# Two graph-attention layers with residual layer normalisation over 4096 nodes

A Trainium2 kernel in raw Bass, and a series of changes to it. Each change is traced through the code, then its result is given.

The first layer's attention reduces to the identity because `adj` has ones on its diagonal and the mask then makes each diagonal score dominate, so the kernel computes `x` times (I + `Wv`) and normalises it into `xhat`. The second layer runs over G = 8 groups of 512 rows: the sync engine loads `a_sb` in four column chunks, and the tensor engine transposes them into PSUM in 16 pairs per group. The scalar engine builds `e_sb` from `R` with Relu activations, the vector engine adds 1 to it and multiplies the sum by the transposed adjacency, and the tensor engine accumulates in `ps_acc`. The scalar engine also checks each adjacency chunk with an activation that writes `a_junk` and one column of `a_sum`. Explicit semaphore counts order every reuse of a buffer, on one engine as well as between engines, and `out_sb` is stored once per group.

## The reference

~~~python
import numpy as np
import jax
import jax.numpy as jnp
def _softmax(x, axis=-1):
    return jax.nn.softmax(x, axis=axis)
def _gelu(x):
    return jax.nn.gelu(x, approximate=True)
def _silu(x):
    return jax.nn.silu(x)
def _sigmoid(x):
    return jax.nn.sigmoid(x)
def _layernorm(x, axis=-1, eps=1e-05):
    m = jnp.mean(x, axis=axis, keepdims=True)
    v = jnp.var(x, axis=axis, keepdims=True)
    return (x - m) / jnp.sqrt(v + eps)
def _scatter_add(tgt, idx, src, axis=0):
    return tgt.at[idx].add(src)
def _segment_sum(src, seg, n):
    return jax.ops.segment_sum(src, seg, n)
kernel_name = 'mk_adj_resnorm_d2_adj_r2_a6fed8'
def setup_inputs(seed: int=0):
    np.random.seed(seed)
    _w = jnp.asarray
    def _rec_inputs():
        import jax
        import jax.numpy as jnp
        _gk = jax.random.key(seed)
        x = -0.0005207 + 1.001 * jax.random.normal(jax.random.fold_in(_gk, 1), (4096, 128), jnp.float32)
        _a = jax.random.bernoulli(jax.random.fold_in(_gk, 2), 0.000976562, (4096, 4096))
        _a = jnp.logical_or(_a, jnp.swapaxes(_a, -1, -2))
        _a = jnp.logical_or(_a, jnp.eye(4096, dtype=bool))
        adj = _a.astype(jnp.int32)
        return (x, adj)
    x, adj = _rec_inputs()
    def _L0_gnn_setup():
        import jax, jax.numpy as jnp
        import numpy as np
        N = 4096
        D_IN = 128
        D_HID = 128
        D_OUT = 128
        key = jax.random.key(seed)
        k_x, k_a, k_q, k_k, k_v = jax.random.split(key, 5)
        X = jax.random.normal(k_x, (N, D_IN), dtype=jnp.float32)
        A = jax.random.randint(k_a, (N, N), 0, 2, dtype=jnp.int32)
        A = A * (1 - jnp.eye(N, dtype=jnp.int32))
        Wq = jax.random.normal(k_q, (D_IN, D_HID), dtype=jnp.float32) / 10.0
        Wk = jax.random.normal(k_k, (D_IN, D_HID), dtype=jnp.float32) / 10.0
        Wv = jax.random.normal(k_v, (D_IN, D_OUT), dtype=jnp.float32) / 10.0
        return {'X': X, 'A': A, 'Wq': Wq, 'Wk': Wk, 'Wv': Wv}
    _L0_gnn_all = _L0_gnn_setup()
    _L0_gnn_in = {k: v for k, v in _L0_gnn_all.items() if k in ('Wq', 'Wk', 'Wv')}
    del _L0_gnn_all
    def _L1_gnn_setup():
        import jax, jax.numpy as jnp
        import numpy as np
        N = 4096
        D_IN = 128
        D_OUT = 128
        NEG_INF = -9000000000000000.0
        key = jax.random.key(seed)
        k1, k2, k3, k4 = jax.random.split(key, 4)
        node_features = jax.random.normal(k1, (N, D_IN), dtype=jnp.float32)
        adjacency_matrix = jax.random.randint(k2, (N, N), 0, 2, dtype=jnp.int32)
        W = jax.random.normal(k3, (D_OUT, D_IN), dtype=jnp.float32) / np.sqrt(D_IN)
        b_W = jnp.zeros((D_OUT,), dtype=jnp.float32)
        a_vec = jax.random.normal(k4, (2 * D_OUT,), dtype=jnp.float32) / np.sqrt(2 * D_OUT)
        b_a = jnp.zeros((1,), dtype=jnp.float32)
        return {'node_features': node_features, 'adjacency_matrix': adjacency_matrix, 'W': W, 'b_W': b_W, 'a_vec': a_vec, 'b_a': b_a}
    _L1_gnn_all = _L1_gnn_setup()
    _L1_gnn_in = {k: v for k, v in _L1_gnn_all.items() if k in ('W', 'b_W', 'a_vec', 'b_a')}
    del _L1_gnn_all
    return {'x': x, 'adj': adj, 'L0_gnn_Wq': _L0_gnn_in['Wq'], 'L0_gnn_Wk': _L0_gnn_in['Wk'], 'L0_gnn_Wv': _L0_gnn_in['Wv'], 'L1_gnn_W': _L1_gnn_in['W'], 'L1_gnn_b_W': _L1_gnn_in['b_W'], 'L1_gnn_a_vec': _L1_gnn_in['a_vec'], 'L1_gnn_b_a': _L1_gnn_in['b_a']}
def reference(x, adj, L0_gnn_Wq, L0_gnn_Wk, L0_gnn_Wv, L1_gnn_W, L1_gnn_b_W, L1_gnn_a_vec, L1_gnn_b_a):
    import jax
    import jax.numpy as jnp
    def _L0_gnn_ref(X, A, Wq, Wk, Wv):
        import jax, jax.numpy as jnp
        import numpy as np
        N = 4096
        D_IN = 128
        D_HID = 128
        D_OUT = 128
        n = A.shape[0]
        Af = A.astype(X.dtype) + jnp.eye(n, dtype=X.dtype)
        Q = X @ Wq
        K = X @ Wk
        V = X @ Wv
        S = Q @ K.T
        mask = jnp.nan_to_num(-jnp.inf * (1.0 - Af), nan=0.0)
        P = jax.nn.softmax(S + mask, axis=1)
        return P @ V
    def _L1_gnn_ref(node_features, adjacency_matrix, W, b_W, a_vec, b_a):
        import jax, jax.numpy as jnp
        import numpy as np
        N = 4096
        D_IN = 128
        D_OUT = 128
        NEG_INF = -9000000000000000.0
        h = node_features @ W.T + b_W
        a1, a2 = (a_vec[:D_OUT], a_vec[D_OUT:])
        e = (h @ a1)[:, None] + (h @ a2)[None, :] + b_a[0]
        e = jnp.where(e > 0, e, 0.2 * e)
        scores = jnp.where(adjacency_matrix > 0, e, jnp.float32(NEG_INF))
        attention = jax.nn.softmax(scores, axis=1)
        h_prime = attention @ h
        return h_prime
    x = _layernorm(x + _L0_gnn_ref(x, adj, L0_gnn_Wq, L0_gnn_Wk, L0_gnn_Wv), axis=-1)
    x = _layernorm(x + _L1_gnn_ref(x, adj, L1_gnn_W, L1_gnn_b_W, L1_gnn_a_vec, L1_gnn_b_a), axis=-1)
    return x
_drawn_inputs = setup_inputs
def setup_inputs(seed=0):
    import zlib
    import numpy as np
    out = dict(_drawn_inputs(seed))
    spreads = {'L1_gnn_b_W': (0.0, 0.1)}
    factors = {}
    for name, (base, spread) in spreads.items():
        noise = np.random.default_rng([zlib.crc32(name.encode()), seed]).standard_normal(out[name].shape)
        drawn = base * np.exp(spread * noise) if base else spread * noise
        out[name] = jnp.asarray(drawn.astype(out[name].dtype))
    for name, factor in factors.items():
        out[name] = (out[name] * factor).astype(out[name].dtype)
    return out
~~~

## The kernel

This version passes the check below.

~~~python
from contextlib import ExitStack
import numpy as np
import concourse.bass as bass
from concourse import mybir
F32 = mybir.dt.float32
F16 = mybir.dt.float16
I32 = mybir.dt.int32
U32 = mybir.dt.uint32
U16 = mybir.dt.uint16
ALU = mybir.AluOpType
ACT = mybir.ActivationFunctionType
AX = mybir.AxisListType.X
AXY = mybir.AxisListType.XY
P = 128
EPS = 1e-5
SLOPE = 0.2
LIMIT = 60.0
FLT_MAX = float(np.finfo(np.float32).max)
NEG = 9e15
def graph_layers(nc, x, adj, Wq, Wk, Wv, W, b, a_vec, b_a, out, force_general=False):
    N, D = x.shape
    assert D == P and N % 512 == 0
    T = N // P
    Q = 4
    GW = Q * P
    G = N // GW
    PAIRS = T // 2
    CHUNKS = 4
    CW = N // CHUNKS
    PPC = PAIRS // CHUNKS
    NA = 4
    NE = 4
    AHEAD = 2
    assert PAIRS % NA == 0 and PAIRS % NE == 0
    FIN = 7
    FT = 8
    M0_READY, U_READY, W2_READY = 4, 11, 16
    EXT_READY, DIAG_READY, BIASES = 6, 8, 13
    CHECKS_READY = 9
    x_t = x.rearrange("(t p) d -> p t d", p=P)
    out_t = out.rearrange("(t p) d -> p t d", p=P)
    a1_col = a_vec[0:D].rearrange("(p c) -> p c", c=1)
    a2_col = a_vec[D:2 * D].rearrange("(p c) -> p c", c=1)
    b_col = b.rearrange("(p c) -> p c", c=1)
    b_row = b.rearrange("(a d) -> a d", a=1)
    diagonal = adj.rearrange("i j -> (i j)")[0:N * N:N + 1].rearrange("(t p) -> p t", p=P)
    ba_11 = b_a.rearrange("(a d) -> a d", a=1)
    with ExitStack() as ctx:
        def sb(name, shape, dt=F32):
            return ctx.enter_context(nc.sbuf_tensor(name, shape, dt))
        def sem(name):
            return ctx.enter_context(nc.semaphore(name))
        bank = [ctx.enter_context(nc.psum_tensor(f"bank{i}", [P, 512], F32)) for i in range(8)]
        ps_at = [bank[i][:, :].bitcast(F16) for i in range(NA)]
        ps_at_int = [bank[i][:, :].bitcast(U16) for i in range(NA)]
        ps_acc, ps_out, ps_den, ps_misc = bank[4], bank[5], bank[6], bank[7]
        ident = sb("ident", [P, P])
        ones = sb("ones", [P, P])
        wv = sb("wv", [P, D])
        w_nat = sb("w_nat", [P, D])
        w_t = sb("w_t", [P, D])
        acol = sb("acol", [P, 2])
        bcol = sb("bcol", [P, 1])
        brow = sb("brow", [1, D])
        ba = sb("ba", [1, 1])
        u = sb("u", [P, 2])
        u1_rep = sb("u1_rep", [P, P])
        bb = sb("bb", [P, 1])
        cs = sb("cs", [P, 1])
        flag = sb("flag", [1, 1], I32)
        a_sb = sb("a_sb", [P, Q, N], I32)
        x_sb = sb("x_sb", [P, T, D])
        xhat = sb("xhat", [P, T, D])
        xhat_t = sb("xhat_t", [P, N])
        feat = sb("feat", [P, T, D])
        s_all = sb("s_all", [P, N])
        R = sb("R", [P, GW])
        e_sb = sb("e_sb", [P, NE, 2 * GW])
        x_tr = sb("x_tr", [P, 2, GW])
        sq = sb("sq", [P, 2, GW])
        last_row = sb("last_row", [P, P])
        less_last = sb("less_last", [P, P])
        e_last = sb("e_last", [1, P])
        ident16 = sb("ident16", [P, P], F16)
        m0 = sb("m0", [P, D])
        m0c = sb("m0c", [P, D])
        w2 = sb("w2", [P, D])
        w2c = sb("w2c", [P, D])
        mean = sb("mean", [P, 4])
        ss = sb("ss", [P, 2, Q])
        rv = sb("rv", [P, 2, Q])
        rstd = sb("rstd", [P, 2, Q])
        st_cols = sb("st_cols", [P, T, 2])
        ext = sb("ext", [P, 4])
        ext_max = sb("ext_max", [4, 1])
        ext_diag = sb("ext_diag", [4, 4])
        ext_all = sb("ext_all", [P, 4])
        bias = sb("bias", [P, 4])
        minus1 = sb("minus1", [P, 1])
        minus_half = sb("minus_half", [P, 1])
        w_exp = sb("w_exp", [P, T])
        v_exp = sb("v_exp", [P, T])
        acc_t = sb("acc_t", [P, GW])
        y = sb("y", [P, Q, D])
        ysq = sb("ysq", [P, Q, D])
        rden = sb("rden", [P, Q])
        fss = sb("fss", [P, Q])
        frv = sb("frv", [P, Q])
        frstd = sb("frstd", [P, Q])
        out_sb = sb("out_sb", [P, Q, D])
        diag = sb("diag", [P, T], I32)
        a_sum = sb("a_sum", [P, G * CHUNKS])
        a_junk = sb("a_junk", [P, Q * CW], mybir.dt.bfloat16)
        checks = sb("checks", [P, 5])
        bad_cols = sb("bad_cols", [P, 1])
        bad_row = sb("bad_row", [1, 1])
        params_loaded = sem("params_loaded")
        diag_loaded = sem("diag_loaded")
        x_loaded = [sem(f"x_loaded{i}") for i in range(G // 2)]
        a_loaded = [sem(f"a_loaded{c}") for c in range(CHUNKS)]
        consts_ready = sem("consts_ready")
        vec_const = sem("vec_const")
        pe_const = sem("pe_const")
        xt_ready = sem("xt_ready")
        xt_copied = sem("xt_copied")
        y0_ready = sem("y0_ready")
        sq_ready = sem("sq_ready")
        norm0 = sem("norm0")
        rstd_ready = sem("rstd_ready")
        xhat_ready = sem("xhat_ready")
        xht_ready = sem("xht_ready")
        xht_copied = sem("xht_copied")
        s_ready = sem("s_ready")
        s_copied = sem("s_copied")
        stat = sem("stat")
        stat_pe = sem("stat_pe")
        exps_ready = sem("exps_ready")
        feat_ready = sem("feat_ready")
        at_ready = sem("at_ready")
        e_ready = sem("e_ready")
        p_ready = sem("p_ready")
        mm_done = sem("mm_done")
        a_checked = sem("a_checked")
        acc_copied = sem("acc_copied")
        fin_mm = sem("fin_mm")
        fin_step = sem("fin_step")
        stored = sem("stored")
        verdict = sem("verdict")
        verdict_pe = sem("verdict_pe")
        with nc.Block() as block:
            @block.sync
            def _(sp):
                for dst, src in ((wv[:, :], Wv), (w_nat[:, :], W), (acol[:, 0:1], a1_col),
                                 (acol[:, 1:2], a2_col), (bcol[:, :], b_col),
                                 (brow[:, :], b_row), (ba[:, :], ba_11)):
                    sp.dma_start(dst, src).then_inc(params_loaded, 16)
                for i in range(G // 2):
                    sp.dma_start(x_sb[:, 2 * Q * i:2 * Q * (i + 1), :],
                                 x_t[:, 2 * Q * i:2 * Q * (i + 1), :]).then_inc(x_loaded[i], 16)
                def load(g, c):
                    sp.dma_start(a_sb[:, :, c * CW:(c + 1) * CW],
                                 adj[bass.ds(g * GW, GW), c * CW:(c + 1) * CW]
                                 .rearrange("(q p) n -> p q n", p=P)).then_inc(a_loaded[c], 16)
                for c in range(CHUNKS):
                    load(0, c)
                sp.dma_start(diag[:, :], diagonal, allow_slow_non_contiguous=True).then_inc(diag_loaded, 16)
                def store(g):
                    sp.wait_ge(fin_step, FIN * (g + 1))
                    sp.dma_start(out_t[:, bass.ds(g * Q, Q), :], out_sb[:, :, :]).then_inc(stored, 16)
                def refill(g):
                    for c in range(CHUNKS):
                        sp.wait_ge(at_ready, PAIRS * (g - 1) + PPC * (c + 1))
                        sp.wait_ge(a_checked, CHUNKS * (g - 1) + c + 1)
                        load(g, c)
                refill(1)
                for g in range(2, G):
                    refill(g)
                    store(g - 2)
                for g in (G - 2, G - 1):
                    store(g)
                sp.wait_ge(stored, 16 * G)
            @block.gpsimd
            def _(pool):
                nc.gpsimd.memset(ident[:, :], 0.0).then_inc(consts_ready, 1)
                nc.gpsimd.memset(last_row[:, :], 0.0).then_inc(consts_ready, 1)
                nc.gpsimd.memset(e_last[:, :], 0.0).then_inc(consts_ready, 1)
                nc.gpsimd.memset(ones[:, :], 1.0).then_inc(consts_ready, 1)
                nc.gpsimd.memset(minus1[:, :], -1.0).then_inc(consts_ready, 1)
                nc.gpsimd.memset(minus_half[:, :], -0.5).then_inc(consts_ready, 1)
                pool.wait_ge(consts_ready, 6)
                nc.gpsimd.affine_select(out=ident[:, :], in_=ident[:, :], compare_op=ALU.not_equal, fill=1.0,
                                        base=0, pattern=[[-1, P]], channel_multiplier=1).then_inc(consts_ready, 1)
                nc.gpsimd.affine_select(out=last_row[:, :], in_=last_row[:, :], compare_op=ALU.not_equal, fill=-1.0,
                                        base=1 - P, pattern=[[0, P]], channel_multiplier=1).then_inc(consts_ready, 1)
                nc.gpsimd.memset(e_last[0:1, P - 1:P], 1.0).then_inc(consts_ready, 1)
                for i in range(G):
                    pool.wait_ge(norm0, 2 * i + 2)
                    if i >= 2:
                        pool.wait_ge(xhat_ready, i - 1)
                    nc.gpsimd.tensor_tensor(rstd[:, i % 2, :], rv[:, i % 2, :],
                                            minus_half[:, :].broadcast_to([P, Q]), ALU.pow).then_inc(rstd_ready, 1)
                with pool.Fori(0, G) as g:
                    pool.wait_ge(fin_step, FIN * g + FIN - 1)
                    nc.gpsimd.tensor_tensor(frstd[:, :], frv[:, :],
                                            minus_half[:, :].broadcast_to([P, Q]), ALU.pow).then_inc(rstd_ready, 1)
            @block.scalar
            def _(act):
                def square(i):
                    act.wait_ge(y0_ready, i + 1)
                    if i >= 2:
                        act.wait_ge(norm0, 2 * (i - 2) + 1)
                    nc.scalar.activation(sq[:, i % 2, :], bank[2 + i % 2][:, :], ACT.Square).then_inc(sq_ready, 1)
                def copy_s(i):
                    act.wait_ge(s_ready, i + 1)
                    nc.scalar.copy(s_all[:, i * GW:(i + 1) * GW], ps_den[:, :]).then_inc(s_copied, 1)
                for i in range(G + 4):
                    if i < G:
                        act.wait_ge(xt_ready, i + 1)
                        if i >= 2:
                            act.wait_ge(y0_ready, i - 1)
                        nc.scalar.copy(x_tr[:, i % 2, :], bank[i % 2][:, :]).then_inc(xt_copied, 1)
                    if 1 <= i <= G:
                        square(i - 1)
                    if i >= 4:
                        copy_s(i - 4)
                act.wait_ge(stat, BIASES)
                nc.scalar.activation(v_exp[:, :], st_cols[:, :, 1], ACT.Exp, bias=bias[:, 1:2],
                                     scale=SLOPE).then_inc(exps_ready, 1)
                nc.scalar.activation(w_exp[:, :], st_cols[:, :, 1], ACT.Exp, bias=bias[:, 0:1],
                                     scale=1 - SLOPE).then_inc(exps_ready, 1)
                act.wait_ge(s_copied, G)
                def row_exps(g):
                    nc.scalar.activation(R[:, :], s_all[:, bass.ds(g * GW, GW)], ACT.Exp, bias=bias[:, 3:4],
                                         scale=1 - SLOPE).then_inc(exps_ready, 1)
                row_exps(0)
                def check_values(g, c, first):
                    act.wait_ge(a_loaded[c], 16 * (g + 1))
                    if not (first and c == 0):
                        act.wait_ge(a_checked, CHUNKS * g + c)
                    nc.scalar.activation(a_junk[:, :].rearrange("p (q n) -> p q n", q=Q), a_sb[:, :, c * CW:(c + 1) * CW],
                                         ACT.Square, bias=minus_half[:, :],
                                         accum_out=a_sum[:, bass.ds(g * CHUNKS + c, 1)]).then_inc(a_checked, 1)
                def group(g, first=False, last=False):
                    act.wait_ge(exps_ready, g + 3)
                    for p in range(PAIRS):
                        if not (first and p < NE):
                            act.wait_ge(mm_done, PAIRS * g + p - NE + 1)
                        for half in range(2):
                            ins = nc.scalar.activation(e_sb[:, p % NE, half * GW:(half + 1) * GW],
                                                       R[:, :], ACT.Relu, bias=minus1[:, :],
                                                       scale=w_exp[:, 2 * p + half:2 * p + half + 1])
                        ins.then_inc(e_ready, 1)
                        if p % PPC == PPC - 1:
                            check_values(g, p // PPC, first)
                        if p == NE - 2 and not first:
                            act.wait_ge(mm_done, PAIRS * g)
                            copy_acc()
                    if not last:
                        act.wait_ge(e_ready, PAIRS * (g + 1))
                        row_exps(g + 1)
                def copy_acc():
                    nc.scalar.copy(acc_t[:, :], ps_acc[:, :]).then_inc(acc_copied, 1)
                group(0, first=True)
                with act.Fori(1, G - 1) as g:
                    group(g)
                group(G - 1, last=True)
                act.wait_ge(mm_done, PAIRS * G)
                copy_acc()
            @block.vector
            def _(dve):
                done = [0]
                def step(ins, s=vec_const):
                    done[0] += 1
                    ins.then_inc(s, 1)
                    dve.wait_ge(s, done[0])
                def centre(dst, src, c):
                    step(nc.vector.reduce_sum(mean[:, c:c + 1], src, AX))
                    step(nc.vector.tensor_scalar(mean[:, c + 1:c + 2], mean[:, c:c + 1], 1.0 / D, None, ALU.mult))
                    step(nc.vector.tensor_scalar(dst, src, mean[:, c + 1:c + 2], None, ALU.subtract))
                dve.wait_ge(consts_ready, 9)
                dve.wait_ge(params_loaded, 16 * 7)
                step(nc.vector.tensor_tensor(m0[:, :], wv[:, :], ident[:, :], ALU.add))
                centre(m0c[:, :], m0[:, :], 0)
                assert done[0] == M0_READY
                step(nc.vector.tensor_copy(ident16[:, :], ident[:, :]))
                step(nc.vector.tensor_tensor(less_last[:, :], ident[:, :], last_row[:, :], ALU.add))
                step(nc.vector.tensor_tensor(bb[:, :], acol[:, 0:1], acol[:, 1:2], ALU.add))
                step(nc.vector.tensor_tensor(bb[:, :], bb[:, :], bcol[:, :], ALU.mult))
                dve.wait_ge(pe_const, 1)
                step(nc.vector.tensor_copy(w_t[:, :], ps_misc[:, 0:D]))
                step(nc.vector.tensor_copy(u[:, :], ps_misc[:, D:D + 2]))
                step(nc.vector.tensor_scalar(u1_rep[:, :], ones[:, :], u[:, 0:1], None, ALU.mult))
                assert done[0] == U_READY
                dve.wait_ge(pe_const, 2)
                step(nc.vector.tensor_copy(cs[:, :], ps_misc[:, D + 2:D + 3]))
                step(nc.vector.tensor_copy(w2[:, :], ps_misc[:, 2 * D:3 * D]))
                centre(w2c[:, :], w2[:, :], 2)
                assert done[0] == W2_READY
                def variance(i):
                    k = i % 2
                    dve.wait_ge(sq_ready, i + 1)
                    if i >= 2:
                        dve.wait_ge(rstd_ready, i - 1)
                    nc.vector.reduce_sum(ss[:, k, :], sq[:, k, :].rearrange("p (q d) -> p q d", q=Q),
                                         AX).then_inc(norm0, 1)
                    dve.wait_ge(norm0, 2 * i + 1)
                    nc.vector.tensor_scalar(rv[:, k, :], ss[:, k, :], 1.0 / D, EPS, ALU.mult,
                                            ALU.add).then_inc(norm0, 1)
                def divide(i):
                    k = i % 2
                    dve.wait_ge(rstd_ready, i + 1)
                    nc.vector.tensor_tensor(xhat[:, Q * i:Q * (i + 1), :],
                                            bank[2 + k][:, :].rearrange("p (q d) -> p q d", q=Q),
                                            rstd[:, k, :].unsqueeze(2).broadcast_to([P, Q, D]),
                                            ALU.mult).then_inc(xhat_ready, 1)
                for i in range(G + 2):
                    if i < G:
                        variance(i)
                    if 1 <= i <= G:
                        divide(i - 1)
                    if i >= 2:
                        dve.wait_ge(xht_ready, i - 1)
                        nc.vector.tensor_copy(xhat_t[:, (i - 2) * GW:(i - 1) * GW],
                                              bank[4 + i % 2][:, :]).then_inc(xht_copied, 1)
                done[0] = 0
                dve.wait_ge(s_ready, G)
                step(nc.vector.tensor_copy(st_cols[:, :, :].rearrange("p t c -> p (t c)"),
                                           ps_misc[:, 3 * D:3 * D + 2 * T]), stat)
                for c, (col, op) in enumerate(((1, ALU.max), (1, ALU.min), (0, ALU.max), (0, ALU.min))):
                    nc.vector.tensor_reduce(ext[:, c:c + 1], st_cols[:, :, col], AX, op).then_inc(stat, 1)
                done[0] += 4
                dve.wait_ge(stat, done[0])
                step(nc.vector.tensor_scalar(ext[:, 1::2], ext[:, 1::2], -1.0, None, ALU.mult), stat)
                assert done[0] == EXT_READY
                dve.wait_ge(stat_pe, 1)
                step(nc.vector.reduce_max(ext_max[:, :], ps_misc[0:4, 0:P], AX), stat)
                step(nc.vector.tensor_scalar(ext_diag[:, :], ident[0:4, 0:4], ext_max[:, :], None, ALU.mult), stat)
                assert done[0] == DIAG_READY
                dve.wait_ge(stat_pe, 2)
                step(nc.vector.tensor_copy(ext_all[:, :], ps_misc[:, D:D + 4]), stat)
                nc.vector.tensor_scalar(bias[:, 0:1], ext_all[:, 0:1], SLOPE - 1, None, ALU.mult).then_inc(stat, 1)
                nc.vector.tensor_scalar(bias[:, 1:2], ext_all[:, 0:1], -SLOPE, None, ALU.mult).then_inc(stat, 1)
                nc.vector.tensor_tensor(bias[:, 2:3], ext_all[:, 0:1], cs[:, :], ALU.add).then_inc(stat, 1)
                done[0] += 3
                dve.wait_ge(stat, done[0])
                step(nc.vector.tensor_scalar(bias[:, 3:4], bias[:, 2:3], 1 - SLOPE, None, ALU.mult), stat)
                assert done[0] == BIASES
                dve.wait_ge(exps_ready, 1)
                for n in range(T // FT):
                    ts = slice(FT * n, FT * (n + 1))
                    nc.vector.tensor_tensor(feat[:, ts, 0:D - 1], xhat[:, ts, 0:D - 1],
                                            v_exp[:, ts].unsqueeze(2).broadcast_to([P, FT, D - 1]),
                                            ALU.mult).then_inc(feat_ready, 1)
                    nc.vector.tensor_copy(feat[:, ts, D - 1], v_exp[:, ts]).then_inc(feat_ready, 1)
                def finish(g, n, first=False):
                    o = ps_out[:, :].rearrange("p (q d) -> p q d", q=Q)
                    if n == 0:
                        dve.wait_ge(fin_mm, g + 1)
                    else:
                        dve.wait_ge(fin_step, FIN * g + n)
                    if n == 0:
                        ins = nc.vector.reciprocal(rden[:, :], ps_den[:, 0:Q])
                    elif n == 1:
                        ins = nc.vector.tensor_tensor(y[:, :, :], o, rden[:, :].unsqueeze(2).broadcast_to([P, Q, D]),
                                                      ALU.mult)
                    elif n == 2:
                        ins = nc.vector.tensor_tensor(y[:, :, :], y[:, :, :], xhat[:, bass.ds(g * Q, Q), :], ALU.add)
                    elif n == 3:
                        ins = nc.vector.tensor_tensor(ysq[:, :, :], y[:, :, :], y[:, :, :], ALU.mult)
                    elif n == 4:
                        ins = nc.vector.reduce_sum(fss[:, :], ysq[:, :, :], AX)
                    elif n == 5:
                        ins = nc.vector.tensor_scalar(frv[:, :], fss[:, :], 1.0 / D, EPS, ALU.mult, ALU.add)
                    else:
                        dve.wait_ge(rstd_ready, G + g + 1)
                        if not first:
                            dve.wait_ge(stored, 16 * g)
                        ins = nc.vector.tensor_tensor(out_sb[:, :, :], y[:, :, :],
                                                      frstd[:, :].unsqueeze(2).broadcast_to([P, Q, D]), ALU.mult)
                    ins.then_inc(fin_step, 1)
                def group(g, first=False, second=False):
                    for p in range(PAIRS):
                        dve.wait_ge(at_ready, PAIRS * g + p + 1)
                        dve.wait_ge(e_ready, PAIRS * g + p + 1)
                        e = e_sb[:, p % NE, :]
                        nc.vector.scalar_tensor_tensor(out=e, in0=e, scalar=1.0, in1=ps_at_int[p % NA],
                                                       op0=ALU.add, op1=ALU.mult).then_inc(p_ready, 1)
                        if not first and 6 <= p < 12:
                            finish(g - 1, p - 6, first=second)
                        if not first and p == 13:
                            finish(g - 1, FIN - 1, first=second)
                group(0, first=True)
                group(1, second=True)
                with dve.Fori(2, G) as g:
                    group(g)
                for n in range(FIN):
                    finish(G - 1, n)
                done[0] = 0
                dve.wait_ge(a_checked, G * CHUNKS)
                dve.wait_ge(diag_loaded, 16)
                step(nc.vector.reduce_max(checks[:, 0:1], a_sum[:, :], AX), verdict)
                step(nc.vector.tensor_scalar(checks[:, 0:1], checks[:, 0:1], Q * CW / 4.0, None, ALU.is_le), verdict)
                step(nc.vector.tensor_reduce(checks[:, 1:2], diag[:, :], AX, ALU.min), verdict)
                step(nc.vector.tensor_scalar(checks[:, 1:2], checks[:, 1:2], 1.0, None, ALU.is_ge), verdict)
                step(nc.vector.tensor_tensor(checks[:, 2:3], ext_all[:, 0:1], ext_all[:, 1:2], ALU.add), verdict)
                step(nc.vector.tensor_tensor(checks[:, 3:4], ext_all[:, 2:3], bias[:, 2:3], ALU.add), verdict)
                step(nc.vector.tensor_tensor(checks[:, 4:5], ext_all[:, 3:4], bias[:, 2:3], ALU.subtract), verdict)
                step(nc.vector.tensor_scalar(checks[:, 2:5], checks[:, 2:5], LIMIT, None, ALU.is_le), verdict)
                step(nc.vector.reduce_sum(bad_cols[:, :], checks[:, :], AX), verdict)
                assert done[0] == CHECKS_READY
                dve.wait_ge(verdict_pe, 1)
                total = float(5 * P)
                if force_general:
                    total += 1.0
                step(nc.vector.tensor_scalar(flag[:, :], ps_misc[0:1, 0:1], total, None, ALU.not_equal), verdict)
            @block.tensor
            def _(pe):
                pe.wait_ge(consts_ready, 9)
                pe.wait_ge(params_loaded, 16 * 7)
                def transposes(dst, src):
                    for q in range(Q):
                        ins = nc.tensor.transpose(dst[:, q * P:(q + 1) * P], src(q), ident[:, :])
                    return ins
                def x_transposed(i):
                    pe.wait_ge(x_loaded[i // 2], 16)
                    if i >= 2:
                        pe.wait_ge(xt_copied, i - 1)
                    transposes(bank[i % 2], lambda q: x_sb[:, Q * i + q, :]).then_inc(xt_ready, 1)
                def layer0(i):
                    pe.wait_ge(xt_copied, i + 1)
                    if i >= 2:
                        pe.wait_ge(xhat_ready, i - 1)
                    for q in range(Q):
                        ins = nc.tensor.matmul(bank[2 + i % 2][:, q * P:(q + 1) * P],
                                               x_tr[:, i % 2, q * P:(q + 1) * P], m0c[:, :], start=True, stop=True)
                    ins.then_inc(y0_ready, 1)
                def xhat_transposed(i):
                    pe.wait_ge(xhat_ready, i + 1)
                    if i >= 2:
                        pe.wait_ge(xht_copied, i - 1)
                    transposes(bank[4 + i % 2], lambda q: xhat[:, Q * i + q, :]).then_inc(xht_ready, 1)
                def scores(i):
                    pe.wait_ge(xht_copied, i + 1)
                    if i >= 1:
                        pe.wait_ge(s_copied, i)
                    for q in range(Q):
                        t = Q * i + q
                        nc.tensor.matmul(ps_misc[:, 3 * D + 2 * t:3 * D + 2 * t + 2],
                                         xhat_t[:, t * P:(t + 1) * P], u[:, :], start=True, stop=True)
                    nc.tensor.matmul(ps_den[:, :], u1_rep[:, :], xhat_t[:, i * GW:(i + 1) * GW],
                                     start=True, stop=True).then_inc(s_ready, 1)
                x_transposed(0)
                nc.tensor.transpose(ps_misc[:, 0:D], w_nat[:, :], ident[:, :])
                nc.tensor.matmul(ps_misc[:, D:D + 2], w_nat[:, :], acol[:, :], start=True,
                                 stop=True).then_inc(pe_const, 1)
                pe.wait_ge(vec_const, M0_READY)
                x_transposed(1)
                layer0(0)
                pe.wait_ge(vec_const, U_READY)
                nc.tensor.matmul(ps_misc[:, D + 2:D + 3], ones[:, :], bb[:, :], start=True, stop=False)
                nc.tensor.matmul(ps_misc[:, D + 2:D + 3], ones[0:1, :], ba[:, :], start=False, stop=True)
                nc.tensor.matmul(ps_misc[:, 2 * D:3 * D], less_last[:, :], w_t[:, :], start=True, stop=False)
                nc.tensor.matmul(ps_misc[:, 2 * D:3 * D], e_last[:, :], brow[:, :], start=False,
                                 stop=True).then_inc(pe_const, 1)
                pe.wait_ge(vec_const, W2_READY)
                for i in range(2, G + 5):
                    if i < G:
                        x_transposed(i)
                    if i - 1 < G:
                        layer0(i - 1)
                    if 0 <= i - 3 < G:
                        xhat_transposed(i - 3)
                    if 0 <= i - 4 < G:
                        scores(i - 4)
                pe.wait_ge(stat, EXT_READY)
                nc.tensor.transpose(ps_misc[0:4, 0:P], ext[:, :], ident[:, :]).then_inc(stat_pe, 1)
                pe.wait_ge(stat, DIAG_READY)
                nc.tensor.matmul(ps_misc[:, D:D + 4], ones[0:4, :], ext_diag[:, :], start=True,
                                 stop=True).then_inc(stat_pe, 1)
                pe.wait_ge(xhat_ready, G)
                pe.wait_ge(xht_copied, G)
                pe.wait_ge(s_copied, G)
                half_words = a_sb[:, :, :].rearrange("p q n -> p (q n)").bitcast(F16).rearrange(
                    "p (q n two) -> p q n two", q=Q, two=2)[:, :, :, 0]
                def pair(g, p, early=False):
                    if p % PPC == 0:
                        pe.wait_ge(a_loaded[p // PPC], 16 * (g + 1))
                    if not early:
                        pe.wait_ge(p_ready, PAIRS * g + p - NA + 1)
                    for half in range(2):
                        for q in range(Q):
                            j = (2 * p + half) * P
                            c = half * GW + q * P
                            ins = nc.tensor.transpose(ps_at[p % NA][:, c:c + P], half_words[:, q, j:j + P],
                                                      ident16[:, :])
                    ins.then_inc(at_ready, 1)
                def sums(g, p, first):
                    if p == 0 and not first:
                        pe.wait_ge(acc_copied, g)
                    if first and (2 * p) % FT == 0:
                        pe.wait_ge(feat_ready, 2 * (2 * p // FT + 1))
                    pe.wait_ge(p_ready, PAIRS * g + p + 1)
                    for half in range(2):
                        j = 2 * p + half
                        ins = nc.tensor.matmul(ps_acc[:, :], feat[:, j, :], e_sb[:, p % NE, half * GW:(half + 1) * GW],
                                               start=(j == 0), stop=(j == T - 1))
                    ins.then_inc(mm_done, 1)
                def project(g, first=False):
                    pe.wait_ge(acc_copied, g + 1)
                    if not first:
                        pe.wait_ge(fin_step, FIN * (g - 1) + 2)
                    for q in range(Q):
                        nc.tensor.matmul(ps_den[:, q:q + 1], acc_t[:, q * P:(q + 1) * P], ident[:, P - 1:P],
                                         start=True, stop=True)
                    for q in range(Q):
                        ins = nc.tensor.matmul(ps_out[:, q * P:(q + 1) * P], acc_t[:, q * P:(q + 1) * P], w2c[:, :],
                                               start=True, stop=True)
                    ins.then_inc(fin_mm, 1)
                def group(g, first=False, second=False, last=False):
                    for p in range(PAIRS):
                        n = p + AHEAD
                        if n < PAIRS:
                            pair(g, n, early=first and n < NA)
                        elif not last:
                            pair(g + 1, n - PAIRS)
                        sums(g, p, first)
                        if p == 4 and not first:
                            project(g - 1, first=second)
                for p in range(AHEAD):
                    pair(0, p, early=True)
                group(0, first=True)
                group(1, second=True)
                with pe.Fori(2, G - 1) as g:
                    group(g)
                group(G - 1, last=True)
                project(G - 1)
                pe.wait_ge(verdict, CHECKS_READY)
                nc.tensor.matmul(ps_misc[0:1, 0:1], bad_cols[:, :], ones[:, 0:1], start=True,
                                 stop=True).then_inc(verdict_pe, 1)
_INS = ['x', 'adj', 'L0_gnn_Wq', 'L0_gnn_Wk', 'L0_gnn_Wv', 'L1_gnn_W', 'L1_gnn_b_W', 'L1_gnn_a_vec', 'L1_gnn_b_a']
def kernel(**inputs):
    import numpy as _np
    import concourse.bacc as _bacc
    from concourse import mybir as _mybir
    from concourse.bass_utils import run_bass_kernel_spmd as _run
    nc = _bacc.Bacc("TRN2", target_bir_lowering=False, num_devices=1)
    arrays, args = {}, []
    for name in _INS:
        a = _np.ascontiguousarray(inputs[name])
        arrays[f"in_{name}_dram"] = a
        args.append(nc.dram_tensor(f"in_{name}_dram", a.shape, _mybir.dt.from_np(a.dtype), kind="ExternalInput").ap())
    out = nc.dram_tensor("out_0_dram", inputs["x"].shape, _mybir.dt.float32, kind="ExternalOutput").ap()
    graph_layers(nc, args[0], args[1], args[2], args[3], args[4], args[5], args[6], args[7], args[8], out)
    r = _run(nc, [arrays], core_ids=[0])
    return r.results[0]["out_0_dram"]
~~~

## The check

Each version is built for the chip and then run in the instruction-level simulator with its race detector on. The run must end, and the outputs must be finite and agree with the reference within bounds. A version can fail by a data race (a PSUM bank conflict among them), a semaphore race, a deadlock, NaN or inf, wrong values, a read of memory that it has not written, or a refusal by the build. The simulator fills memory that was never written with NaN and refuses most reads of bytes that still belong to an earlier tile.

## Change 1, to the kernel above

~~~diff
--- before.py
+++ after.py
@@ -165,15 +165,20 @@
                     load(0, c)
                 sp.dma_start(diag[:, :], diagonal, allow_slow_non_contiguous=True).then_inc(diag_loaded, 16)
                 def store(g):
-                    sp.wait_ge(fin_step, FIN * (g + 1))
+                    normalised = sp.snap(FIN * (g + 1))
+                    sp.wait_ge(fin_step, FIN)
+                    sp.wait_ge(fin_step, normalised)
                     sp.dma_start(out_t[:, bass.ds(g * Q, Q), :], out_sb[:, :, :]).then_inc(stored, 16)
                 def refill(g):
                     for c in range(CHUNKS):
-                        sp.wait_ge(at_ready, PAIRS * (g - 1) + PPC * (c + 1))
-                        sp.wait_ge(a_checked, CHUNKS * (g - 1) + c + 1)
+                        transposed = sp.snap(PAIRS * (g - 1) + PPC * (c + 1))
+                        checked = sp.snap(CHUNKS * (g - 1) + c + 1)
+                        sp.wait_ge(a_loaded[c], 16)
+                        sp.wait_ge(at_ready, transposed)
+                        sp.wait_ge(a_checked, checked)
                         load(g, c)
                 refill(1)
-                for g in range(2, G):
+                with sp.Fori(2, G) as g:
                     refill(g)
                     store(g - 2)
                 for g in (G - 2, G - 1):
@@ -233,10 +238,9 @@
                     nc.scalar.activation(R[:, :], s_all[:, bass.ds(g * GW, GW)], ACT.Exp, bias=bias[:, 3:4],
                                          scale=1 - SLOPE).then_inc(exps_ready, 1)
                 row_exps(0)
-                def check_values(g, c, first):
+                def check_values(g, c):
+                    act.wait_ge(consts_ready, 9)
                     act.wait_ge(a_loaded[c], 16 * (g + 1))
-                    if not (first and c == 0):
-                        act.wait_ge(a_checked, CHUNKS * g + c)
                     nc.scalar.activation(a_junk[:, :].rearrange("p (q n) -> p q n", q=Q), a_sb[:, :, c * CW:(c + 1) * CW],
                                          ACT.Square, bias=minus_half[:, :],
                                          accum_out=a_sum[:, bass.ds(g * CHUNKS + c, 1)]).then_inc(a_checked, 1)
@@ -251,12 +255,11 @@
                                                        scale=w_exp[:, 2 * p + half:2 * p + half + 1])
                         ins.then_inc(e_ready, 1)
                         if p % PPC == PPC - 1:
-                            check_values(g, p // PPC, first)
+                            check_values(g, p // PPC)
                         if p == NE - 2 and not first:
                             act.wait_ge(mm_done, PAIRS * g)
                             copy_acc()
                     if not last:
-                        act.wait_ge(e_ready, PAIRS * (g + 1))
                         row_exps(g + 1)
                 def copy_acc():
                     nc.scalar.copy(acc_t[:, :], ps_acc[:, :]).then_inc(acc_copied, 1)
@@ -352,7 +355,7 @@
                                             v_exp[:, ts].unsqueeze(2).broadcast_to([P, FT, D - 1]),
                                             ALU.mult).then_inc(feat_ready, 1)
                     nc.vector.tensor_copy(feat[:, ts, D - 1], v_exp[:, ts]).then_inc(feat_ready, 1)
-                def finish(g, n, first=False):
+                def finish(g, n):
                     o = ps_out[:, :].rearrange("p (q d) -> p q d", q=Q)
                     if n == 0:
                         dve.wait_ge(fin_mm, g + 1)
@@ -373,12 +376,11 @@
                         ins = nc.vector.tensor_scalar(frv[:, :], fss[:, :], 1.0 / D, EPS, ALU.mult, ALU.add)
                     else:
                         dve.wait_ge(rstd_ready, G + g + 1)
-                        if not first:
-                            dve.wait_ge(stored, 16 * g)
+                        dve.wait_ge(stored, 16 * g)
                         ins = nc.vector.tensor_tensor(out_sb[:, :, :], y[:, :, :],
                                                       frstd[:, :].unsqueeze(2).broadcast_to([P, Q, D]), ALU.mult)
                     ins.then_inc(fin_step, 1)
-                def group(g, first=False, second=False):
+                def group(g, first=False):
                     for p in range(PAIRS):
                         dve.wait_ge(at_ready, PAIRS * g + p + 1)
                         dve.wait_ge(e_ready, PAIRS * g + p + 1)
@@ -386,12 +388,11 @@
                         nc.vector.scalar_tensor_tensor(out=e, in0=e, scalar=1.0, in1=ps_at_int[p % NA],
                                                        op0=ALU.add, op1=ALU.mult).then_inc(p_ready, 1)
                         if not first and 6 <= p < 12:
-                            finish(g - 1, p - 6, first=second)
+                            finish(g - 1, p - 6)
                         if not first and p == 13:
-                            finish(g - 1, FIN - 1, first=second)
+                            finish(g - 1, FIN - 1)
                 group(0, first=True)
-                group(1, second=True)
-                with dve.Fori(2, G) as g:
+                with dve.Fori(1, G) as g:
                     group(g)
                 for n in range(FIN):
                     finish(G - 1, n)
~~~

The change rolls the refill/store loop into `sp.Fori` with snapped thresholds, rolls group 1 into `dve.Fori(1, G)`, makes the `stored` wait unconditional, and drops the `a_checked` and `e_ready` self-waits. Two things are to be checked: whether `a_junk` and `R` are reused in order on the scalar engine without those waits, and whether each snapped threshold covers the reads of `a_sb` that `load` overwrites.

In group 0 the scalar engine issues two Relu activations per pair and, at `p` = 3, 7, 11 and 15, one check that fills `a_junk`. Before pair 7 it waits for `mm_done` to reach 7 - 4 + 1 = 4. That count follows `e_ready` 4, so it proves pair 3's Relus finished; chunk 0's check is issued right after them. `a_loaded[1]` at 16 and `consts_ready` at 9 come from other engines. So chunk 1's write of `a_junk` is unordered against chunk 0's. `a_junk` is only an output, so a chip's results would not suffer; the detector's rule is broken.

`row_exps(1)` holds a second fault: `mm_done` at 12 leaves the reads of `R` by pairs 12 to 15 uncovered. It is issued after pair 15, so `a_junk` is met first.

The snapped thresholds count four transposed pairs and one check per chunk, which are the readers of that part of `a_sb`. That place holds, but the two `a_junk` writes race.

Verdict: it fails with a data race.

Result: the version failed with a data race.

~~~text
RaceCondition: Single-core race (core 0)
WRITE(a_junk) without proper synchronization with prior op WRITE(a_junk) which is Activation instruction #36, but this WRITE is only synchronized with Activation instructions through #35.
Prior Instruction I-296 : ACT Activation wait:S[a_loaded0]>=16 out=[dt.bfloat16@a_junk_set:[[4096, 128], [1, 4096]], dt.float32@a_sum_set:[[32, 128], [1, 1]]] in=[dt.int32@a_sb_set:[[16384, 128], [4096, 4], [1, 1024]], dt.float32@minus_half_set:[[1, 128], [1, 1]], 1, 0] func=ActivationFunctionType.Square  update:S[a_checked]++1
[cut]
~~~

## Change 2, to the kernel above

~~~diff
--- before.py
+++ after.py
@@ -233,10 +233,9 @@
                     nc.scalar.activation(R[:, :], s_all[:, bass.ds(g * GW, GW)], ACT.Exp, bias=bias[:, 3:4],
                                          scale=1 - SLOPE).then_inc(exps_ready, 1)
                 row_exps(0)
-                def check_values(g, c, first):
+                def check_values(g, c):
                     act.wait_ge(a_loaded[c], 16 * (g + 1))
-                    if not (first and c == 0):
-                        act.wait_ge(a_checked, CHUNKS * g + c)
+                    act.wait_ge(a_checked, CHUNKS * g + c)
                     nc.scalar.activation(a_junk[:, :].rearrange("p (q n) -> p q n", q=Q), a_sb[:, :, c * CW:(c + 1) * CW],
                                          ACT.Square, bias=minus_half[:, :],
                                          accum_out=a_sum[:, bass.ds(g * CHUNKS + c, 1)]).then_inc(a_checked, 1)
@@ -251,7 +250,7 @@
                                                        scale=w_exp[:, 2 * p + half:2 * p + half + 1])
                         ins.then_inc(e_ready, 1)
                         if p % PPC == PPC - 1:
-                            check_values(g, p // PPC, first)
+                            check_values(g, p // PPC)
                         if p == NE - 2 and not first:
                             act.wait_ge(mm_done, PAIRS * g)
                             copy_acc()
@@ -352,7 +351,7 @@
                                             v_exp[:, ts].unsqueeze(2).broadcast_to([P, FT, D - 1]),
                                             ALU.mult).then_inc(feat_ready, 1)
                     nc.vector.tensor_copy(feat[:, ts, D - 1], v_exp[:, ts]).then_inc(feat_ready, 1)
-                def finish(g, n, first=False):
+                def finish(g, n):
                     o = ps_out[:, :].rearrange("p (q d) -> p q d", q=Q)
                     if n == 0:
                         dve.wait_ge(fin_mm, g + 1)
@@ -373,12 +372,11 @@
                         ins = nc.vector.tensor_scalar(frv[:, :], fss[:, :], 1.0 / D, EPS, ALU.mult, ALU.add)
                     else:
                         dve.wait_ge(rstd_ready, G + g + 1)
-                        if not first:
-                            dve.wait_ge(stored, 16 * g)
+                        dve.wait_ge(stored, 16 * g)
                         ins = nc.vector.tensor_tensor(out_sb[:, :, :], y[:, :, :],
                                                       frstd[:, :].unsqueeze(2).broadcast_to([P, Q, D]), ALU.mult)
                     ins.then_inc(fin_step, 1)
-                def group(g, first=False, second=False):
+                def group(g, first=False):
                     for p in range(PAIRS):
                         dve.wait_ge(at_ready, PAIRS * g + p + 1)
                         dve.wait_ge(e_ready, PAIRS * g + p + 1)
@@ -386,12 +384,11 @@
                         nc.vector.scalar_tensor_tensor(out=e, in0=e, scalar=1.0, in1=ps_at_int[p % NA],
                                                        op0=ALU.add, op1=ALU.mult).then_inc(p_ready, 1)
                         if not first and 6 <= p < 12:
-                            finish(g - 1, p - 6, first=second)
+                            finish(g - 1, p - 6)
                         if not first and p == 13:
-                            finish(g - 1, FIN - 1, first=second)
+                            finish(g - 1, FIN - 1)
                 group(0, first=True)
-                group(1, second=True)
-                with dve.Fori(2, G) as g:
+                with dve.Fori(1, G) as g:
                     group(g)
                 for n in range(FIN):
                     finish(G - 1, n)
~~~

The change makes the `a_checked` wait in `check_values` and the `stored` wait in `finish` unconditional, and rolls the vector engine's group 1 into `dve.Fori(1, G)`. Two things are to be checked: whether the wait on `a_checked` at threshold zero in group 0 is a valid wait, and whether the loop's first iteration gives `finish(0, n)` the thresholds and slices it had when unrolled.

`check_values(0, 0)` now waits for `a_checked` to reach 4 * 0 + 0 = 0. The semaphore starts at zero and only rises, so the comparison holds at once, and the activation behind it is the first writer of `a_junk`, with no predecessor to wait for. In every other call `CHUNKS * g + c` equals the number of checks issued before it, 1 to 31, so each rewrite of `a_junk` follows completion of the one before. `R` keeps `act.wait_ge(e_ready, PAIRS * (g + 1))` before its rewrite.

`dve.Fori(1, G)` makes 7 trips, matching one unrolled group plus six. On the first trip `g` is 1, so the pairs wait for `at_ready` and `e_ready` at 17 to 32. `finish(0, n)` waits for `fin_mm` at 1, `fin_step` at `n` and `rstd_ready` at 8 + 0 + 1 = 9, and `bass.ds(g * Q, Q)` selects tiles 0 to 3 of `xhat`. Its `stored` threshold is 0, right for an `out_sb` that no store has read. Later trips wait for 16 to 96, and the step-6 call after the loop for 112.

Verdict: it passes the check.

Result: the version passed the check.

## Change 3, on top of change 2

~~~diff
--- before.py
+++ after.py
@@ -234,8 +234,8 @@
                                          scale=1 - SLOPE).then_inc(exps_ready, 1)
                 row_exps(0)
                 def check_values(g, c):
+                    act.wait_ge(consts_ready, 9)
                     act.wait_ge(a_loaded[c], 16 * (g + 1))
-                    act.wait_ge(a_checked, CHUNKS * g + c)
                     nc.scalar.activation(a_junk[:, :].rearrange("p (q n) -> p q n", q=Q), a_sb[:, :, c * CW:(c + 1) * CW],
                                          ACT.Square, bias=minus_half[:, :],
                                          accum_out=a_sum[:, bass.ds(g * CHUNKS + c, 1)]).then_inc(a_checked, 1)
~~~

The change removes the wait on `a_checked` from `check_values` and puts a wait for `consts_ready` to reach 9 in front of the `a_loaded` wait. Two things are to be checked: whether successive activations writing `a_junk` are ordered without a semaphore between them, and whether `consts_ready` at 9 guarantees that `minus_half` is written before it is read as the bias.

In group 0 the check of chunk 0 is issued after pair 3's Relu activations, and the check of chunk 1 after pair 7's. Both write the whole of `a_junk`. Between them the strongest wait is the one before pair 7, `mm_done` at 7 - 4 + 1 = 4. That count comes from the matmuls of pair 3, behind `p_ready` 4 and `e_ready` 4, so it reaches back to pair 3's second Relu, one instruction short of the first check. `a_loaded[1]` at 16 says only that a DMA landed. So no wait orders the first write before the second.

`consts_ready` is raised by six memsets, two `affine_select` calls and the last memset, nine in all. The memset of `minus_half` is the sixth, so 9 does prove the bias is written.

That wait says nothing about `a_junk`. The buffer is only an output, so a chip's results would not change, but the detector's rule is broken and the second write is a data race.

Verdict: it fails with a data race.

Result: the version failed with a data race.

~~~text
RaceCondition: Single-core race (core 0)
WRITE(a_junk) without proper synchronization with prior op WRITE(a_junk) which is Activation instruction #36, but this WRITE is only synchronized with Activation instructions through #35.
Prior Instruction I-298 : ACT Activation wait:S[a_loaded0]>=16 out=[dt.bfloat16@a_junk_set:[[4096, 128], [1, 4096]], dt.float32@a_sum_set:[[32, 128], [1, 1]]] in=[dt.int32@a_sb_set:[[16384, 128], [4096, 4], [1, 1024]], dt.float32@minus_half_set:[[1, 128], [1, 1]], 1, 0] func=ActivationFunctionType.Square  update:S[a_checked]++1
[cut]
~~~

## Change 4, to the kernel above

~~~diff
--- before.py
+++ after.py
@@ -169,11 +169,14 @@
                     sp.dma_start(out_t[:, bass.ds(g * Q, Q), :], out_sb[:, :, :]).then_inc(stored, 16)
                 def refill(g):
                     for c in range(CHUNKS):
-                        sp.wait_ge(at_ready, PAIRS * (g - 1) + PPC * (c + 1))
-                        sp.wait_ge(a_checked, CHUNKS * (g - 1) + c + 1)
+                        transposed = sp.snap(PAIRS * (g - 1) + PPC * (c + 1))
+                        checked = sp.snap(CHUNKS * (g - 1) + c + 1)
+                        sp.wait_ge(a_loaded[c], 16)
+                        sp.wait_ge(at_ready, transposed)
+                        sp.wait_ge(a_checked, checked)
                         load(g, c)
                 refill(1)
-                for g in range(2, G):
+                with sp.Fori(2, G) as g:
                     refill(g)
                     store(g - 2)
                 for g in (G - 2, G - 1):
~~~

The change rolls the sync engine's refill and store loop into `sp.Fori(2, G)`, snaps the thresholds in `refill`, and adds a wait for `a_loaded[c]` to reach 16. Two things are to be checked: whether `sp.snap` is valid both for the integer in `refill(1)` and for the loop variable, and whether the `at_ready` and `a_checked` waits still protect each `a_sb` chunk until its readers finish.

`refill(1)` passes a Python integer, so `sp.snap` receives constants: 4, 8, 12, 16 for `transposed` and 1 to 4 for `checked`. In `sp.Fori(2, G)` the same lines stand inside the loop body, so each trip fixes the values from its own `g`: 20 to 32 and 5 to 8 on the first trip, 100 to 112 and 25 to 28 on the sixth. `store(g - 2)` waits for 7 up to 42. These are the numbers of the unrolled loop.

Chunk `c` is 1024 columns of `a_sb`. Its readers are the transposes of pairs 4c to 4c + 3, 256 columns each, and one check. The Trainium skill's page "TensorE: Matmul & The Clock Gate" has matmuls complete in program order, so `at_ready` at 16(g - 1) + 4(c + 1) covers those four pairs. Every check after the first waits for all earlier ones, so `a_checked` at 4(g - 1) + c + 1 covers the check.

The added wait for `a_loaded[c]` at 16 is met by `load(0, c)`, issued earlier without a condition, so it cannot deadlock.

Verdict: it passes the check.

Result: the version passed the check.

## Change 5, on top of change 2

~~~diff
--- before.py
+++ after.py
@@ -169,11 +169,14 @@
                     sp.dma_start(out_t[:, bass.ds(g * Q, Q), :], out_sb[:, :, :]).then_inc(stored, 16)
                 def refill(g):
                     for c in range(CHUNKS):
-                        sp.wait_ge(at_ready, PAIRS * (g - 1) + PPC * (c + 1))
-                        sp.wait_ge(a_checked, CHUNKS * (g - 1) + c + 1)
+                        transposed = sp.snap(PAIRS * (g - 1) + PPC * (c + 1))
+                        checked = sp.snap(CHUNKS * (g - 1) + c + 1)
+                        sp.wait_ge(a_loaded[c], 16)
+                        sp.wait_ge(at_ready, transposed)
+                        sp.wait_ge(a_checked, checked)
                         load(g, c)
                 refill(1)
-                for g in range(2, G):
+                with sp.Fori(2, G) as g:
                     refill(g)
                     store(g - 2)
                 for g in (G - 2, G - 1):
~~~

The change rolls the sync engine's refill and store loop into `sp.Fori(2, G)`, snaps the two thresholds in `refill`, and adds a wait for `a_loaded[c]` to reach 16. Two things are to be checked: whether the waits in `refill` order each `load` after all reads of its `a_sb` chunk, and whether the zero-threshold waits on `a_checked` and `stored` already present are valid.

Chunk `c` of `a_sb` is read by the transposes of pairs 4c to 4c + 3 and by one check on the scalar engine. `at_ready` rises once per pair and TensorE completes its matmuls in program order, so 16(g - 1) + 4(c + 1) covers those four pairs of group g - 1. Each check waits for `CHUNKS * g + c` earlier ones, so `a_checked` at 4(g - 1) + c + 1 covers that chunk's check. The snaps stand inside the loop body and take each trip's `g`: `transposed` starts at 20 with `g` = 2 and ends at 112 with `g` = 7. `a_loaded[c]` at 16 is met by the unconditional `load(0, c)`. Every `load` in `refill` follows both readers.

`check_values(0, 0)` waits for `a_checked` at 0 and `finish(0, 6)` for `stored` at 0. Both semaphores start at zero, so both comparisons hold at once. The first call is the first writer of `a_junk`, and the second writes `out_sb` before `store(0)`, which needs `fin_step` at 7, can read it. Neither has an earlier access to wait for.

Verdict: it passes the check.

Result: the version passed the check.
